# A change to a kernel

A Trainium2 kernel in raw Bass. Each change is traced through the code before it is run; then its result is given, and at the end why.

## The inputs

From the reference program:

~~~python
kernel_name = 'mk_xattn_seq_d4_seqx_r8_1d9a0a'
~~~

The reference program's inputs, by name, type and shape:

~~~text
x: float32 [16, 128, 256]
ctx_2048: float32 [16, 128, 256]
mask_1x1xSxS2_fc1: float32 [1, 1, 128, 128]
mask_Bx1xSxS2_ff1: float32 [16, 1, 128, 128]
L0_xattn_ln1_s: float32 [256]
L0_xattn_ln1_b: float32 [256]
L0_xattn_w_qkv: float32 [256, 768]
L0_xattn_b_qkv: float32 [768]
L0_xattn_w_ao: float32 [256, 256]
L0_xattn_b_ao: float32 [256]
L0_xattn_ln2_s: float32 [256]
L0_xattn_ln2_b: float32 [256]
L0_xattn_w_q: float32 [256, 256]
L0_xattn_b_q: float32 [256]
L0_xattn_w_kv: float32 [256, 512]
L0_xattn_b_kv: float32 [512]
L0_xattn_w_co: float32 [256, 256]
L0_xattn_b_co: float32 [256]
L0_xattn_ln3_s: float32 [256]
L0_xattn_ln3_b: float32 [256]
L0_xattn_w1: float32 [256, 1024]
L0_xattn_b1: float32 [1024]
L0_xattn_w2: float32 [1024, 256]
L0_xattn_b2: float32 [256]
L1_xattn_Wqkv0: float32 [3072, 128]
L1_xattn_Wqkv1: float32 [3072, 128]
L1_xattn_Winj0: float32 [3072, 128]
L1_xattn_Winj1: float32 [3072, 128]
L1_xattn_Wo: float32 [128, 1024]
L1_xattn_bo: float32 [128]
L1_xattn_r_w_bias: float32 [16, 64]
L2_xattn_Wq: float32 [16, 128]
L2_xattn_bq: float32 [16]
L2_xattn_Wk: float32 [16, 128]
L2_xattn_bk: float32 [16]
L2_xattn_Wv: float32 [128, 128]
L2_xattn_bv: float32 [128]
L3_xattn_theta_w: float32 [64, 128]
L3_xattn_theta_b: float32 [64]
L3_xattn_phi_w: float32 [64, 128]
L3_xattn_phi_b: float32 [64]
L3_xattn_g_w: float32 [64, 128]
L3_xattn_g_b: float32 [64]
L3_xattn_w_w: float32 [128, 64]
L3_xattn_w_b: float32 [128]
L3_xattn_bn_gamma: float32 [128]
L3_xattn_bn_beta: float32 [128]
L3_xattn_bn_mean: float32 [128]
L3_xattn_bn_var: float32 [128]
~~~

## The kernel

This version passes the check below. Parts that the changes do not touch are left out, as marked.

~~~python
from contextlib import ExitStack
import numpy as np
import concourse.bass as bass
from concourse import mybir
F32 = mybir.dt.float32
F32R = mybir.dt.float32r
ALU = mybir.AluOpType
ACT = mybir.ActivationFunctionType
AX = mybir.AxisListType
P = 128
B = 16
D = 256
# ... lines 13 to 21 left out
class Event:
    def __init__(self, ctx, nc, name, per, unit=1, credit=1):
        self.sem = ctx.enter_context(nc.semaphore(name))
        self.per, self.unit, self.credit = per * unit, unit, credit
    def at(self, i, k=0):
        return self.sem, (i + 1) * self.per + (k + 1) * self.unit
class Banks:
    def __init__(self, ctx, nc, tag, names, banks):
        n = len(banks)
        assert len(names) % n == 0
        self.place = {name: (k % n, k // n) for k, name in enumerate(names)}
# ... lines 33 to 37 left out
    def free(self, name, i):
        j, k = self.place[name]
        return self.out_ev[j].at(i, k - 1)
    def full(self, name, i):
        j, k = self.place[name]
        return self.full_ev[j].at(i, k)
# ... lines 44 to 46 left out
    def fills(self, name):
        return self.full_ev[self.place[name][0]].sem
    def reads(self, name):
        return self.out_ev[self.place[name][0]].sem
# ... lines 51 to 57 left out
ROWS = {n: k * D for k, n in enumerate(("bv0", "bao", "bcv", "bco", "b2", "bvpg"))}
def program(nc, x, ctx_in, ctxT, smask, cmask, cols_in, rows_in, wqkv_in, wao_in, wq_in, wkv_in, wco_in,
            w1_in, w2_in, wz_in, wi_in, wo_in, wqk2_in, wvpg_in, theta_in, ww_in, out, dbg=None, phases="ABC"):
    with ExitStack() as ctx:
# ... lines 62 to 64 left out
        xs = sb("xs", [P, B, D])
# ... lines 66 to 88 left out
        if dbg is not None:
            s_dbg = ctx.enter_context(nc.semaphore("s_dbg"))
            block = nc.Block()
            with block:
                @block.sync
                def _(sp):
                    sp.dma_start(dbg.rearrange("b p d -> p b d"), xs[:, :, :]).then_inc(s_dbg, 16)
                    sp.wait_ge(s_dbg, 16)
def layer0(nc, v):
    (psum, xs, ident, mean_w, cols, half_neg, col) = (v[n] for n in (
        "psum", "xs", "ident", "mean_w", "cols", "half_neg", "col"))
# ... lines 100 to 102 left out
    NB = 2
# ... lines 104 to 110 left out
    with ExitStack() as ctx:
# ... lines 112 to 116 left out
        def event(name, per, unit=1, credit=1):
            e = Event(ctx, nc, name, per, unit, credit)
# ... lines 119 to 170 left out
        PLACE = {name: (k % 2, k // 2) for k, (name, _) in enumerate(FILLED)}
# ... lines 172 to 176 left out
        def free(name, i):
            bank, k = PLACE[name]
            return lin_out[bank].at(i - OFF[name], k - 1)
        def full(name, i):
            bank, k = PLACE[name]
            return lin_full[bank].at(i - OFF[name], k)
# ... lines 183 to 195 left out
        def start(bank):
            order = [n for n, _ in FILLED if PLACE[n][0] == bank]
            return len(order) + next(g * len(order) + k for g in range(BODIES) for k, n in enumerate(order)
# ... lines 199 to 205 left out
        rstd_done = [event(f"rstd{k}_done", 1) for k in range(3)]
# ... lines 207 to 252 left out
        def of_pair(event, i, p, a, u, per=1):
# ... lines 254 to 260 left out
            return event.at(at[0], at[1] // per)
# ... lines 262 to 268 left out
        def early_inputs(s):
            return (ub[:, :, :] if s else xs[:, 0:NB, :]).rearrange("p b (c l) -> p c b l", c=2)
        block = ctx.enter_context(nc.Block())
        @block.sync
        def _(sp):
            for e in events:
                if e not in lin_full and e not in lin_out:
                    sp.nop().then_inc(e.sem, e.credit * e.per)
            for bank in range(2):
                sp.nop().then_inc(lin_full[bank].sem, start(bank))
                sp.nop().then_inc(lin_out[bank].sem, start(bank))
            def load_x(i):
                sp.dma_start(x_in[:, :, :], v["x"].rearrange("b s d -> s b d")[:, bass.ds(i * NB, NB), :])\
                    .then_inc(input_in.sem, 16)
            def load_ctx(i):
                sp.dma_start(cT[:, :, :], v["ctxT"].rearrange("(c p) t -> p c t", c=2)[:, :, bass.ds(i * TOK, TOK)])\
                    .then_inc(ctxT_in.sem, 16)
            def load_mask(i):
                sp.dma_start(cross_mul[:, :, :], v["cmask"].rearrange("b q k -> q b k")[:, bass.ds(i * NB, NB), :])\
# ... lines 288 to 292 left out
            def next_ctx(i):
                sp.wait_ge(*full("cv", i - 1))
# ... lines 295 to 313 left out
            for n, w in enumerate(raws):
# ... lines 315 to 324 left out
        def _(pool):
# ... lines 326 to 334 left out
            pool.affine_select(out=ident[:, :], in_=ident[:, :], compare_op=ALU.not_equal, fill=1.0, base=0,
                               pattern=[[-1, P]], channel_multiplier=1).then_inc(consts_made, 1)
            pool.affine_select(out=head_rows[:, :], in_=head_rows[:, :], compare_op=ALU.is_ge, fill=0.0, base=0,
                               pattern=[[-HD0, 8]], channel_multiplier=1).then_inc(ident_step, 1)
            pool.wait_ge(ident_step, 3)
            pool.affine_select(out=head_rows[:, :], in_=head_rows[:, :], compare_op=ALU.is_ge, fill=0.0,
# ... lines 341 to 343 left out
            def inverse_std(i, p, k):
# ... lines 345 to 348 left out
                pool.tensor_tensor(rstd[:, k, :], var_eps[:, k, :], half_neg[:, 0:NB], ALU.pow)\
                    .then_inc(rstd_done[k].sem, 1)
# ... lines 351 to 367 left out
            def early_rests():
                for n in (2, 3):
                    for k, (low, raw) in enumerate(zip(early(lows[n]), early(raws[n]))):
                        pool.wait_ge(early_hi, 4 * k + n + 1)
                        pool.tensor_tensor(low, raw, first_hi[:, n, 2 * k:2 * k + 2, :].bitcast(F32), ALU.subtract)
# ... lines 373 to 400 left out
        def _(pe):
            def bank(name, i):
                pe.wait_ge(*free(name, i))
# ... lines 404 to 422 left out
            def tokens_out(i, name, w, at, src, chunks, batches, g):
                ps = bank(name, i)
                for n, b in enumerate(batches):
# ... lines 426 to 439 left out
            def linear(i, g, name):
# ... lines 441 to 450 left out
                elif name == "q":
                    pe.wait_ge(*out("T0", i))
                    features_out(i, name, wqkv, 0, lnT[0], g)
                elif name == "k":
                    features_out(i, name, wqkv, D, lnT[0], g)
                elif name == "v":
                    tokens_out(i, name, wqkv, 2 * D, lnT[0], 2, both, g)
                elif name == "o":
                    tokens_out(i, name, wao, 0, oT[0], 2, both, g)
                elif name == "cq":
                    pe.wait_ge(*out("T1", i))
                    features_out(i, name, wq, 0, lnT[1], g)
                elif name == "ck":
                    pe.wait_ge(*ctxT_in.at(i))
                    features_out(i, name, wkv, 0, cT, g)
                elif name == "cv":
                    tokens_out(i, name, wkv, D, cT, 2, both, g)
                elif name == "co":
                    tokens_out(i, name, wco, 0, oT[1], 2, both, g)
                elif name[0] == "f":
# ... lines 471 to 474 left out
                elif g == R0 - 1:
# ... lines 476 to 578 left out
        def _(act):
            def affine(i, name, dsts, g):
                act.wait_ge(*full(name, i))
# ... lines 582 to 585 left out
            def hidden(i, g, f):
                name = f"f{f}"
                act.wait_ge(*full(name, i))
# ... lines 589 to 599 left out
            def read(i, g, name):
                if name[0] == "T":
                    k = int(name[1])
                    act.wait_ge(*full(("v", "cq", "f3")[k], i - 1))
                    affine(i, name, [(lnT[k][:, m, :], m, col("ln_b", 2 * k + m), col("ln_s", 2 * k + m))
                                     for m in range(2)], g)
                elif name in ("q", "cq"):
# ... lines 607 to 612 left out
                elif name in ("k", "ck"):
# ... lines 614 to 622 left out
            def copy_turned(a, i, u, ri, n):
# ... lines 624 to 627 left out
                nc.scalar.copy(ring_t[:, n % RE, :], turn_bank).then_inc(probsT_done.sem, 1)
            def early_rounding():
                act.wait_ge(l1_weights_in, 64)
                act.wait_ge(first_u_in, 16)
                for k in range(2):
                    for n, raw in enumerate(raws):
                        nc.scalar.copy(first_hi[:, n, 2 * k:2 * k + 2, :], early(raw)[k]).then_inc(early_hi, 1)
                    nc.scalar.copy(zu[0][:, k, :, :, :], early_inputs(k)).then_inc(early_zu_hi, 1)
# ... lines 636 to 691 left out
        def _(dve):
# ... lines 693 to 701 left out
            def normalise(i, p, k, src):
                dve.wait_ge(*rstd_done[k].at(i))
                dve.wait_ge(*full(f"T{k}", i - 1))
# ... lines 705 to 712 left out
            def spread_values(i, g, name, a, bias):
                if g == 0:
                    dve.wait_ge(vm_zeroed, a + 1)
                dve.wait_ge(*full(name, i))
# ... lines 717 to 723 left out
            def add_product(i, g, name, dst, src, k):
                dve.wait_ge(*full(name, i))
# ... lines 726 to 739 left out
            def gated(i, p, f):
                if f == 0:
                    dve.wait_ge(*full("y1", i - 1))
# ... lines 743 to 746 left out
            def output(i, g, b):
                name = f"y{b}"
                dve.wait_ge(*full(name, i))
                if b == 0:
                    dve.wait_ge(*residual_biased[2].at(i))
                read_out(name, nc.vector.scalar_tensor_tensor(
                    out=xs[:, bass.ds(i * NB + b, 1), :].rearrange("p a d -> p (a d)"), in0=lin(name)[:, 0:D],
                    scalar=0.5, in1=x_mlp[:, b, :], op0=ALU.mult, op1=ALU.add), g)
# ... lines 755 to 771 left out
            def divide(a, i, u, ri, n):
                b = u // QUAD
                dve.wait_ge(*pv_done.at(ri, n // QUAD))
                if u == 0:
                    dve.wait_ge(*(full("co", i - 1) if a else full("o", i - 1)))
# ... lines 777 to 816 left out
            def body(j, g):
# ... lines 818 to 831 left out
                pairs(output, -5, 0)
# ... lines 833 to 845 left out
                pairs(output, -5, 1)
# ... lines 847 to 884 left out
class Turns:
    def __init__(self, ctx, nc, tag, order, banks):
        self.place = {key: (k % 2, k // 2) for k, key in enumerate(order)}
# ... lines 888 to 892 left out
    def first(self, key):
        return self.place[key][1] == 0
    def free(self, key, i=0):
        j, k = self.place[key]
        assert k > 0
        return self.out_sem[j], k
    def full(self, key, i=0):
        j, k = self.place[key]
        return self.full_sem[j], k + 1
# ... lines 902 to 904 left out
    def fills(self, key):
        return self.full_sem[self.place[key][0]]
    def reads(self, key):
        return self.out_sem[self.place[key][0]]
# ... lines 909 to 911 left out
def third_stage(nc, v, ctx, late, joins):
    (psum, xs, ident, half_neg, col) = (v[n] for n in ("psum", "xs", "ident", "half_neg", "col"))
# ... lines 914 to 955 left out
    work = Turns(ctx, nc, "l2_work", order, [psum[:, 6 + j, :] for j in range(2)])
# ... lines 957 to 970 left out
    def sync(sp):
# ... lines 972 to 993 left out
        for n in range(HALVES):
            if n % 2 == 0 and n // 2 + 2 < ROUNDS:
                sp.wait_ge(*work.full(("b", n + 1)))
# ... lines 997 to 1030 left out
    def tensor(pe):
        mm = nc.tensor.matmul
        def take(key):
            if work.first(key):
                for w in joins["work_free"]:
                    pe.wait_ge(*w)
            else:
                pe.wait_ge(*work.free(key))
            return work.psum(key)
        def queries_keys(i):
# ... lines 1041 to 1047 left out
            for t in range(2):
                for b in range(G):
                    src = xs[:, i * G + b, :] if t == 0 else cg[i % 2][:, b, :]
                    last = mm(ps[b * QROWS:(b + 1) * QROWS, t * D:(t + 1) * D], wqk[:, t, :], src,
                              start=True, stop=True)
            last.then_inc(work.fills(("qk", i)), 1)
        def values(n, b):
# ... lines 1055 to 1059 left out
            last.then_inc(work.fills(key), 1)
# ... lines 1061 to 1075 left out
        def thetas(n):
# ... lines 1077 to 1080 left out
            last.then_inc(work.fills(("t", n)), 1)
        def gram(n):
# ... lines 1083 to 1089 left out
            last.then_inc(work.fills(("g", n)), 1)
# ... lines 1091 to 1107 left out
        def times_v(n):
# ... lines 1109 to 1112 left out
            elif n < HALVES - 1:
# ... lines 1114 to 1119 left out
        def heads(n):
# ... lines 1121 to 1124 left out
            last.then_inc(work.fills(("h", n)), 1)
# ... lines 1126 to 1152 left out
    def scalar(act):
        def read_queries_keys(i):
            act.wait_ge(*work.full(("qk", i)))
            if i > 0:
                act.wait_ge(scores_done, 4 * i)
            for t, bias in enumerate(("bq2", "bk2")):
                last = nc.scalar.activation(qk[:, t, :], work.psum(("qk", i))[:, t * D:(t + 1) * D], ACT.Identity,
                                            bias=col(bias))
            last.then_inc(work.reads(("qk", i)), 1)
# ... lines 1162 to 1171 left out
        def read_thetas(n):
            act.wait_ge(*work.full(("t", n)))
            if n > 0:
                act.wait_ge(maps_done, n)
            nc.scalar.activation(theta[:, :], work.psum(("t", n))[:, 0:D], ACT.Identity, bias=col("theta_b"))\
                .then_inc(work.reads(("t", n)), 1)
        def read_gram(n):
            act.wait_ge(*work.full(("g", n)))
            if n > 0:
                act.wait_ge(*work.full(("h", n - 1)))
            nc.scalar.activation(gT[:, :], work.psum(("g", n))[:, 0:CI], ACT.Identity, scale=1.0 / D)\
                .then_inc(work.reads(("g", n)), 1)
        def turned_out(n):
# ... lines 1185 to 1187 left out
            nc.scalar.copy(pT[:, 0, :], score_bank[n % 2][0]).then_inc(copied[0], 1)
        def read_heads(n):
            act.wait_ge(*work.full(("h", n)))
            if n > 1:
                act.wait_ge(maps_done, n - 1)
            nc.scalar.copy(hw[:, n % 2, :], work.psum(("h", n))[:, 0:P]).then_inc(work.reads(("h", n)), 1)
# ... lines 1194 to 1214 left out
    def vector(dve):
# ... lines 1216 to 1230 left out
        def read_values(n, b):
# ... lines 1232 to 1234 left out
            dve.wait_ge(*work.full(key))
            nc.vector.tensor_tensor(vpg[:, n % 2, b, :, :], work.psum(key).rearrange("p (j n) -> p j n", j=2),
                                    bvpg[:, :].unsqueeze(1).broadcast_to([P, 2, D]), ALU.add)\
                .then_inc(work.reads(key), 1)
        def add_x(n):
# ... lines 1240 to 1242 left out
            nc.vector.tensor_tensor(x2[:, n % 2, :, :], product(n), xs[:, 2 * n:2 * n + 2, :], ALU.add)\
                .then_inc(x2_made, 1)
        def output(n):
            if n == 0:
                dve.wait_ge(bn_step, 6)
            dve.wait_ge(maps_done, n + 1)
            dve.wait_ge(x2_biased, n + 1)
            if n >= 2:
                dve.wait_ge(out_written[n % 2], 16 * (n // 2))
            nc.vector.scalar_tensor_tensor(out=fin[:, n % 2, :, :], in0=last_map, scalar=bn[:, 2:3],
                                           in1=x2b[:, n % 2, :, :], op0=ALU.mult, op1=ALU.add).then_inc(out_made, 1)
        def step(n):
            more = n + 1 < HALVES
            if not more:
                turned_out(n)
                add_x(n)
                output(n - 1)
# ... lines 1260 to 1266 left out
            if n > 0:
                output(n - 1)
# ... lines 1269 to 1286 left out
def layers123(nc, v):
    (sb_, psum, xs, ident, mean_w, half_neg, col) = (v[n] for n in (
        "sb", "psum", "xs", "ident", "mean_w", "half_neg", "col"))
    (wz0_raw, wz1_raw, wi0_raw, wi1_raw, wzl0, wzl1, wil0, wil1, zu, first_hi) = (v[n] for n in (
        "wz0_raw", "wz1_raw", "wi0_raw", "wi1_raw", "wzl0", "wzl1", "wil0", "wil1", "zu", "first_hi"))
    NB = 2
# ... lines 1293 to 1297 left out
    with ExitStack() as ctx:
# ... lines 1299 to 1303 left out
        def event(name, per, unit=1):
            e = Event(ctx, nc, "l1_" + name, per, unit)
            events.append(e)
            return e
        def place(name, shape):
            with nc.sbuf_tensor(name + "_raw", shape, F32) as raw:
                pass
            return raw, sb(name, shape, F32R)
        late = {}
        def high(name, tenants):
            with ExitStack() as later:
                for n, *shape in tenants:
                    late[n] = later.enter_context(nc.sbuf_tensor(n, [P, *shape], F32))
            return sb(name, [P, 3 * NQ], F32R)
        wo_raw, wol = place("wol", [P, PAIRS, P])
        wz = [[high(f"wzh{c}", LATE_3[c]) for c in range(2)], [wzl0, wzl1]]
        wi = [[high(f"wih{c}", LATE_3[2 + c]) for c in range(2)], [wil0, wil1]]
        wo = [sb("woh", [P, PAIRS, P], F32R), wol]
        q = [sb(f"q{p}", [P, 2, NB, P], F32R) for p in ("h", "l")]
        k = [sb(f"k{p}", [P, 2, NB, P], F32R) for p in ("h", "l")]
        vs = sb("vs", [P, 2, NB, 2, 4 * HD1])
        prob = sb("prob", [P, RE, 2, BANK])
        pT = sb("pT", [P, NB, 2, BANK])
        aT = [sb(f"aT{p}", [P, 2, NB, D], F32R) for p in ("h", "l")]
        ub = v["ub"]
        y, ysq = (sb(f"l1_{n}", [P, NB, D]) for n in ("y", "ysq"))
        neg_max = sb("l1_neg_max", [P, RE, 2, 2])
        z_sum = sb("l1_z_sum", [P, RE, 2, 2])
        z_inv = sb("l1_z_inv", [P, RE, 2, 2])
        var_eps = sb("l1_var_eps", [P, 4])
        rstd = sb("l1_rstd", [P, 4])
        diag = ysq[:, :, :].rearrange("p b (h c) -> p (b h) c", h=2)
        score_bank = [[psum[:, 2 * b + h, :] for h in range(2)] for b in range(NB)]
        pv_bank = psum[:, 4, :]
        wo_bank = psum[:, 5, :]
# ... lines 1339 to 1344 stand in the diff
            if PARTS[n][0] == "v":
                return w[:, 2 * NQ + int(PARTS[n][1]) * D:2 * NQ + (int(PARTS[n][1]) + 1) * D]
            at = int(PARTS[n][2]) * P
            return w[:, 0:2 * NQ].rearrange("p (t c) -> p t c", t=2)[:, :, at:at + P]
        def rounded(name):
            n = "v" + name[1] if name[0] == "v" else "qk" + name[1]
            if n not in PARTS:
# ... lines 1352 to 1357 stand in the diff
                at = 2 * NQ + int(name[1]) * D
                return first_hi[:, 2 * s + c, 2:4, :].rearrange("p t c -> p (t c)") if (wp, name[1]) == (0, "0") \
                    else w[:, at:at + D]
            at = "qk".index(name[0]) * NQ + int(name[1]) * P
            return first_hi[:, 2 * s + c, "qk".index(name[0]), :] if (wp, name[1]) == (0, "0") else w[:, at:at + P]
        wo_hi, wo_lo, wo_in_place = (w[:, :, :].rearrange("p h o -> p (h o)") for w in (*wo, wo_raw))
        wo_in = sem("l1_wo_in")
        hi_made, z_lo_made, i_lo_made, wo_hi_made, wo_lo_made = (sem(n) for n in (
            "weights_hi_made", "z_weights_lo_made", "i_weights_lo_made", "wo_hi_made", "wo_lo_made"))
        z_hi_later, i_hi_later, lo_later = (sem(n) for n in (
            "z_weights_hi_later", "i_weights_hi_later", "weights_lo_later"))
        FILLS = [("q1", "k1", "v0b1"), ("q2", "k2", "v1b0"), ("q3", "k3", "v1b1", "mean"),
                 ("q4", "k4", "v2b0", "var"), ("q5", "k5", "v2b1"), ("q6", "k6", "v3b0", "inv0"),
                 ("q7", "k7", "inv1", "v3b1"), ("q0+", "k0+", "v0b0+")]
        T_Y, T_READ, T_DIAG, T_ZU = 1, 3, 4, 6
        AHEAD = ["q0", "k0", "v0b0"]
        names = AHEAD + [n for fills in FILLS for n in fills if n[-1] != "+"]
        made = [n for n in names if n[0] in "qkv" and n != "var"]
        split = [n for n in made if n[0] in "qk"]
        work = Banks(ctx, nc, "l1_work", names, [psum[:, 6 + j, :] for j in range(2)])
        events += work.full_ev + work.out_ev
        work_hi = event("work_hi", len(split))
        u_in = event("u_in", 1, 16)
        zu_hi = event("zu_hi", 2)
        zu_lo = event("zu_lo", 2)
        scores_done, max_done, exp_done, z_inv_done, probs_done, turned = (event(n, 2 * STEPS) for n in (
            "scores_done", "max_done", "exp_done", "z_inv_done", "probs_done", "turned"))
        copied = [event(f"pT{h}_copied", STEPS) for h in range(2)]
        pv_done = event("pv_done", PAIRS)
        aT_hi = event("aT_hi", PAIRS)
        aT_lo = event("aT_lo", PAIRS)
        wo_done = event("wo_done", PAIRS)
        y_done = event("y_done", 1)
        centred = event("centred", 1)
        squared = event("squared", 1)
        rstd_done = event("rstd_done", 1)
        diagonal = event("diagonal", 1)
        joins = {"work_free": [work.out(n, R1 - 1) for n in names[-2:]], "product_free": y_done.at(R1),
                 "scores_free": tuple(tuple(copied[h].at(R1 - 1, STEPS - NB + b) for h in range(2)) for b in range(NB))}
        work3, HALVES, sync3, gpsimd3, tensor3, scalar3, vector3 = third_stage(nc, v, ctx, late, joins)
        def fills(i, t, last):
            found = []
            for n in FILLS[t]:
                if n[-1] != "+":
                    found.append((n, i))
                elif not last:
                    found.append((n[:-1], i + 1))
            return found
        def is_made(name):
            return name in made
        def tile_of(name):
            if name[0] == "v":
                return vs[:, int(name[1]) % 2, int(name[3]), :, :].rearrange("p c f -> p (c f)")
            return [w[:, :, :, :].rearrange("p c b l -> p (c b l)") for w in (q if name[0] == "q" else k)]
        def behind(i, n, by):
            return (i, n - by) if n >= by else (i - 1, n - by + PAIRS)
        def rounds(eng, body, tail):
            for i in range(R1):
                body(i, first=i == 0, last=i == R1 - 1)
            tail(R1)
# ... lines 1418 to 1425 stand in the diff
            sp.dma_start(wo_raw[:, :, :], v["wo_in"].rearrange("(h r) o -> r h o", r=P)).then_inc(wo_in, 16)
            for i in range(1, R1):
                sp.wait_ge(*zu_lo.at(i - 1, 1))
                load_u(i)
            sync3(sp)
        @block.gpsimd
        def _(pool):
            def norm(i, t, h):
                pool.wait_ge(*z_inv_done.at(i, 2 * t + h))
                e = prob[:, t % RE, h, :].rearrange("p (t c) -> p t c", t=2)
                pool.tensor_tensor(e, e, z_inv[:, t % RE, h, :].unsqueeze(2).broadcast_to([P, 2, D]), ALU.mult)\
                    .then_inc(probs_done.sem, 1)
            scale_and_shift, norms3, bias3 = gpsimd3(pool)
            def inverse_std(i, name, bank=work):
                pool.wait_ge(*bank.out(name, i))
                pool.tensor_tensor(rstd[:, :], var_eps[:, :], half_neg[:, 0:4], ALU.pow).then_inc(rstd_done.sem, 1)
            def rest_part(n):
                for m, (hi, lo, raw) in enumerate(tensors[2:4]):
                    pool.wait_ge(hi_made, len(tensors) * n + m + 3)
                    pool.tensor_tensor(part(lo, n), part(raw, n), part(hi, n).bitcast(F32), ALU.subtract)\
# ... lines 1446 to 1452 stand in the diff
                for n in range(PAIRS):
                    for b in range(NB):
                        for h in range(2):
                            norm(i, NB * n + b, h)
# ... lines 1457 to 1463 stand in the diff
                norms3(0)
                for n in range(HALVES):
                    if n + 1 < HALVES:
                        norms3(n + 1)
                    if n == 1:
                        inverse_std(i, ("var",), work3)
                    bias3(n)
            for n in range(AT_ONCE):
                rest_part(n)
            pool.wait_ge(wo_hi_made, 1)
            pool.tensor_tensor(wo_lo, wo_in_place, wo_hi.bitcast(F32), ALU.subtract).then_inc(wo_lo_made, 1)
            rounds(pool, body, tail)
        @block.tensor
        def _(pe):
            mm = nc.tensor.matmul
            def project(i, name):
                ps = work.psum(name)
                if i == 0:
                    for w in rounded(name):
                        pe.wait_ge(*w)
                pe.wait_ge(*work.free(name, i))
                pe.wait_ge(*zu_lo.at(i, 1))
                for c in range(2):
                    o = ps[:, c * D:(c + 1) * D]
                    for s in range(2):
                        for wp, xp in ((0, 0), (0, 1), (1, 0)):
                            flags = {"start": (s, wp, xp) == (0, 0, 0), "stop": (s, wp, xp) == (1, 1, 0)}
                            w = columns(s, wp, c, name)
                            if name[0] in "qk":
# ... lines 1493 to 1495 left out
                last.then_inc(work.fills(name), 1)
# ... lines 1497 to 1536 left out
                            at = (2 * (n % 2) + h) * HD1
                            last = mm(pv_bank[h * HD1:(h + 1) * HD1, b * D:(b + 1) * D],
                                      vs[:, n // 2 % 2, b, kt, at:at + HD1], pT[:, b, h, kt * D:(kt + 1) * D],
                                      start=kt == 0, stop=kt == 1)
                last.then_inc(pv_done.sem, 1)
            def times_wo(i, pair):
                pe.wait_ge(*aT_lo.at(i, pair))
                if pair == 0:
                    pe.wait_ge(*y_done.at(i))
                for wp, ap in ((0, 0), (0, 1), (1, 0)):
                    last = mm(wo_bank, wo[wp][:, pair, :], aT[ap][:, pair % 2, :, :].rearrange("p b d -> p (b d)"),
                              start=(pair, wp, ap) == (0, 0, 0), stop=(pair, wp, ap) == (PAIRS - 1, 1, 0))
                last.then_inc(wo_done.sem, 1)
            queries_keys3, values3, scores3, step3, end3 = tensor3(pe)
            def mean(i, name, bank=work):
                pe.wait_ge(*bank.free(name, i))
                pe.wait_ge(*y_done.at(i))
                mm(bank.psum(name), mean_w[:, :], y[:, :, :].rearrange("p b d -> p (b d)"),
                   start=True, stop=True).then_inc(bank.fills(name), 1)
            def variance(i, name, bank=work):
                pe.wait_ge(*bank.free(name, i))
                pe.wait_ge(*squared.at(i))
                for j in range(4):
                    last = mm(bank.psum(name)[:, j:j + 1], ysq[:, j // 2, j % 2 * P:(j % 2 + 1) * P],
                              mean_w[:, 0:1], start=True, stop=True)
                last.then_inc(bank.fills(name), 1)
            def spread(i, name, b, bank=work):
                pe.wait_ge(*bank.free(name, i))
                pe.wait_ge(*diagonal.at(i))
                for j in range(2):
# ... lines 1567 to 1576 stand in the diff
                        variance(r, name)
                    else:
                        spread(r, name, int(name[3]))
            def body(i, first, last):
                for n in range(PAIRS):
                    f = fills(i, n, last)
                    scores(i, n, 0)
# ... lines 1584 to 1600 stand in the diff
                    values3(0, 1)
            def tail(i):
                times_v(i - 1, PAIRS - 2)
                turn(i - 1, PAIRS - 1, 0)
                turn(i - 1, PAIRS - 1, 1)
                times_wo(i - 1, PAIRS - 2)
                scores3(0)
                values3(1, 0)
                times_v(i - 1, PAIRS - 1)
                values3(1, 1)
                times_wo(i - 1, PAIRS - 1)
                for n in range(HALVES):
                    step3(n)
                    if n == 0:
                        mean(i, ("mean",), work3)
                    if n == 1:
                        variance(i, ("var",), work3)
                    if n == 2:
                        spread(i, ("inv0",), 0, work3)
                        spread(i, ("inv1",), 1, work3)
                end3()
            for name in AHEAD:
                project(0, name)
            rounds(pe, body, tail)
        @block.scalar
        def _(act):
            def exponentials(i, n, b, h):
                t = NB * n + b
                act.wait_ge(*max_done.at(i, 2 * t + h))
# ... lines 1630 to 1633 left out
                                                bias=neg_max[:, t % RE, h, qt:qt + 1],
                                                accum_out=z_sum[:, t % RE, h, qt:qt + 1])
                last.then_inc(exp_done.sem, 1)
            def copy_turned(i, n, b):
                act.wait_ge(*turned.at(i, 2 * (NB * n + b)))
                act.wait_ge(*pv_done.at(i, n - 1))
                nc.scalar.copy(pT[:, b, 0, :], score_bank[b][0]).then_inc(copied[0].sem, 1)
            def round_heads(i, n):
                act.wait_ge(*pv_done.at(i, n))
                act.wait_ge(*wo_done.at(i, n - 2))
                nc.scalar.copy(aT[0][:, n % 2, :, :].rearrange("p b d -> p (b d)"), pv_bank).then_inc(aT_hi.sem, 1)
            def round_work(i, name):
                act.wait_ge(*work.full(name, i))
                if name[0] == "q":
                    nc.scalar.activation(tile_of(name)[0], work.psum(name), ACT.Identity,
                                         bias=col("rwb", int(name[1]))).then_inc(work_hi.sem, 1)
                else:
                    nc.scalar.activation(tile_of(name)[0], work.psum(name), ACT.Identity, scale=SCALE)\
                        .then_inc(work_hi.sem, 1)
            def round_z(i):
                if not isinstance(i, int) or i > 0:
                    act.wait_ge(*work.full("v3b1", i - 1))
                nc.scalar.copy(zu[0][:, 0, :, :, :], xs[:, bass.ds(i * NB, NB), :].rearrange(
                    "p b (c l) -> p c b l", c=2)).then_inc(zu_hi.sem, 1)
            def round_u(i):
                act.wait_ge(*u_in.at(i - 1))
                nc.scalar.copy(zu[0][:, 1, :, :, :], ub[:, :, :].rearrange("p b (c l) -> p c b l", c=2))\
                    .then_inc(zu_hi.sem, 1)
            def round_part(n):
# ... lines 1663 to 1670 stand in the diff
                    exponentials(i, n, 0, 0)
                    exponentials(i, n, 0, 1)
                    if n >= 2 or not first:
                        round_heads(*behind(i, n, 2))
                    if f:
                        round_work(f[0][1], f[0][0])
                    exponentials(i, n, 1, 0)
                    if n >= 1 or not first:
                        copy_turned(*behind(i, n, 1), 0)
                    exponentials(i, n, 1, 1)
                    if f:
                        round_work(f[1][1], f[1][0])
                    if n >= 1 or not first:
                        copy_turned(*behind(i, n, 1), 1)
                    if n == T_ZU and not last:
                        round_z(i + 1)
                        round_u(i + 1)
                    if first:
                        for m in IN_TURN[n]:
                            round_later(m)
            read_queries_keys3, exponentials3, step3, end3 = scalar3(act)
            def tail(i):
                read_queries_keys3(0)
                round_heads(i - 1, PAIRS - 2)
                copy_turned(i - 1, PAIRS - 1, 0)
                copy_turned(i - 1, PAIRS - 1, 1)
                exponentials3(0, 0)
                round_heads(i - 1, PAIRS - 1)
                exponentials3(0, 1)
# ... lines 1700 to 1705 left out
            for n in range(1, AT_ONCE):
                round_part(n)
            act.wait_ge(wo_in, 16)
            nc.scalar.copy(wo_hi, wo_in_place).then_inc(wo_hi_made, 1)
            rounds(act, body, tail)
        @block.vector
        def _(dve):
# ... lines 1713 to 1726 left out
            def rest_heads(i, n):
                dve.wait_ge(*aT_hi.at(i, n))
                hi, lo = (w[:, n % 2, :, :].rearrange("p b d -> p (b d)") for w in aT)
                nc.vector.tensor_tensor(lo, pv_bank, hi.bitcast(F32), ALU.subtract).then_inc(aT_lo.sem, 1)
            def rest_work(i, name):
                if name[0] == "v":
                    dve.wait_ge(*work.full(name, i))
                    nc.vector.tensor_copy(tile_of(name), work.psum(name)).then_inc(work.reads(name), 1)
                    return
                dve.wait_ge(*work_hi.at(i, split.index(name)))
                hi, lo = tile_of(name)
                if name[0] == "q":
                    nc.vector.scalar_tensor_tensor(out=lo, in0=work.psum(name), scalar=col("rwb", int(name[1])),
                                                   in1=hi.bitcast(F32), op0=ALU.add, op1=ALU.subtract)\
                        .then_inc(work.reads(name), 1)
                else:
                    nc.vector.scalar_tensor_tensor(out=lo, in0=work.psum(name), scalar=SCALE, in1=hi.bitcast(F32),
                                                   op0=ALU.mult, op1=ALU.subtract).then_inc(work.reads(name), 1)
            def rest_z(i):
                dve.wait_ge(*zu_hi.at(i, 0))
                z = xs[:, bass.ds(i * NB, NB), :].rearrange("p b (c l) -> p c b l", c=2)
                nc.vector.tensor_tensor(zu[1][:, 0, :, :, :], z, zu[0][:, 0, :, :, :].bitcast(F32), ALU.subtract)\
                    .then_inc(zu_lo.sem, 1)
            def rest_u(i):
                dve.wait_ge(*zu_hi.at(i, 1))
                nc.vector.tensor_tensor(zu[1][:, 1, :, :, :], ub[:, :, :].rearrange("p b (c l) -> p c b l", c=2),
                                        zu[0][:, 1, :, :, :].bitcast(F32), ALU.subtract).then_inc(zu_lo.sem, 1)
            def residual(i):
                dve.wait_ge(*wo_done.at(i - 1, PAIRS - 1))
                for b in range(NB):
                    last = nc.vector.scalar_tensor_tensor(
                        out=y[:, b, :], in0=wo_bank[:, b * D:(b + 1) * D], scalar=col("bo"),
                        in1=xs[:, bass.ds((i - 1) * NB + b, 1), :].rearrange("p a d -> p (a d)"),
                        op0=ALU.add, op1=ALU.add)
                last.then_inc(y_done.sem, 1)
            maxima3, inverse_sums3, read_values3, step3, end3 = vector3(dve)
            def centre(i, name, bank=work):
                dve.wait_ge(*bank.full(name, i))
                yy = y[:, :, :].rearrange("p b d -> p (b d)")
                nc.vector.tensor_tensor(yy, yy, bank.psum(name), ALU.subtract).then_inc(bank.reads(name), 1)
                dve.wait_ge(*bank.out(name, i))
                nc.vector.tensor_tensor(ysq[:, :, :], y[:, :, :], y[:, :, :], ALU.mult).then_inc(squared.sem, 1)
            def read_variance(i, name, bank=work):
                dve.wait_ge(*bank.full(name, i))
                nc.vector.tensor_scalar(var_eps[:, :], bank.psum(name)[:, 0:4], EPS, None, ALU.add)\
                    .then_inc(bank.reads(name), 1)
            def make_diagonal(i):
                dve.wait_ge(*rstd_done.at(i))
                for j in range(4):
# ... lines 1776 to 1785 stand in the diff
                    dve.wait_ge(hi_made, len(tensors) * n + m + 1)
                    nc.vector.tensor_tensor(part(lo, n), part(raw, n), part(hi, n).bitcast(F32), ALU.subtract)\
                        .then_inc(z_lo_made, 1)
            def round_later(n):
                for hi, lo, raw in tensors[2:4]:
                    nc.vector.tensor_copy(part(hi, n), part(raw, n)).then_inc(i_hi_later, 1)
            def rests(found, first):
# ... lines 1793 to 1804 stand in the diff
                    maxima(i, n, 0, 0)
                    maxima(i, n, 0, 1)
                    maxima(i, n, 1, 0)
                    maxima(i, n, 1, 1)
                    inverse_sums(i, n, 0, 0)
                    inverse_sums(i, n, 0, 1)
                    if n >= 2 or not first:
                        rest_heads(*behind(i, n, 2))
                    rests(f[0:1], first)
                    if n >= 1 or not first:
                        copy_turned(*behind(i, n, 1), 0)
                    inverse_sums(i, n, 1, 0)
                    rests(f[1:2], first)
                    inverse_sums(i, n, 1, 1)
                    if n >= 1 or not first:
                        copy_turned(*behind(i, n, 1), 1)
# ... lines 1821 to 1833 stand in the diff
                read_values3(0, 0)
                copy_turned(i - 1, PAIRS - 1, 0)
                read_values3(0, 1)
                copy_turned(i - 1, PAIRS - 1, 1)
                maxima3(0, 0)
                maxima3(0, 1)
                inverse_sums3(0, 0)
                read_values3(1, 0)
                rest_heads(i - 1, PAIRS - 1)
                inverse_sums3(0, 1)
                read_values3(1, 1)
                residual(i)
                for n in range(HALVES):
                    step3(n)
                    if n == 0:
                        centre(i, ("mean",), work3)
                    if n == 1:
                        read_variance(i, ("var",), work3)
                    if n == 2:
                        make_diagonal(i)
                        output(i, ("inv0",), 0, bank=work3)
                        output(i, ("inv1",), 1, bank=work3)
                end3()
            rest_part(0)
            for name in AHEAD[:2]:
                rest_work(0, name)
            for n in range(1, AT_ONCE):
# ... lines 1861 to 1867 stand in the diff
    L0, L1, L2, L3 = ((lambda n, p=p: a[p + n]) for p in ("L0_xattn_", "L1_xattn_", "L2_xattn_", "L3_xattn_"))
    def quarters(x):
        return np.tile(np.concatenate([x, np.zeros_like(x)], axis=-1), 4)
    def padded(w):
        return np.concatenate([w, np.zeros_like(w)], axis=1)
    flat = {"ln_s": [L0("ln1_s"), L0("ln2_s"), L0("ln3_s")], "ln_b": [L0("ln1_b"), L0("ln2_b"), L0("ln3_b")],
            "bq0": [L0("b_qkv")[0:D]], "bk0": [L0("b_qkv")[D:2 * D]], "bcq": [L0("b_q")], "bck": [L0("b_kv")[0:D]],
            "b1": [L0("b1")], "bo": [L1("bo")], "rwb": [L1("r_w_bias").reshape(-1)], "bq2": [quarters(L2("bq"))],
            "bk2": [quarters(L2("bk"))], "theta_b": [L3("theta_b")] * 2, "w_b": [L3("w_b")], "gamma": [L3("bn_gamma")],
            "beta": [L3("bn_beta")], "bn_mean": [L3("bn_mean")], "bn_var": [L3("bn_var")]}
    cols = np.zeros((P, NCOLS), np.float32)
    for name, (at, n) in COLS.items():
        vec = np.concatenate(flat[name])
        if vec.size < P:
            vec = np.concatenate([vec, np.zeros(P - vec.size, np.float32)])
        cols[:, at:at + n] = vec.reshape(n, P).T
    rows = np.concatenate([L0("b_qkv")[2 * D:], L0("b_ao"), L0("b_kv")[D:], L0("b_co"), L0("b2"),
                           L2("bv"), L3("phi_b"), L3("g_b")])
    arrays = {
        "x": a["x"], "ctx_in": a["ctx_2048"], "ctxT": a["ctx_2048"].reshape(B * P, D).T,
        "smask": a["mask_1x1xSxS2_fc1"].reshape(P, P), "cmask": a["mask_Bx1xSxS2_ff1"].reshape(B, P, P),
        "cols_in": cols, "rows_in": rows,
        "wqkv_in": L0("w_qkv"), "wao_in": L0("w_ao"), "wq_in": L0("w_q"), "wkv_in": L0("w_kv"),
        "wco_in": L0("w_co"), "w1_in": L0("w1"), "w2_in": L0("w2"),
        "wz_in": np.concatenate([L1("Wqkv0").T, L1("Wqkv1").T]),
        "wi_in": np.concatenate([L1("Winj0").T, L1("Winj1").T]),
        "wo_in": L1("Wo").T,
        "wqk2_in": np.concatenate([padded(L2("Wq").T), padded(L2("Wk").T)], axis=1),
        "wvpg_in": np.concatenate([L2("Wv").T, L3("phi_w").T, L3("g_w").T], axis=1),
# ... lines 1897 to 1910 left out
~~~

## The check

Each version is built for the chip and then run in the instruction-level simulator with its race detector on. The run must end, and the outputs must be finite and agree with the reference within bounds. A version can fail by a data race, a semaphore race, a deadlock, NaN or inf, wrong values, a read of memory that it has not written, or a refusal by the build. The simulator fills memory that was never written with NaN and refuses most reads of bytes that still belong to an earlier tile. The race detector takes semaphore waits and drains, with what follows from them, as order. Queue order serves between TensorE's matmuls and transposes, except in the row-tile case below; on another engine it does not order a compute instruction's write after an earlier compute instruction's read, whatever the distance. It also counts as data races, when nothing orders them, two engines on one PSUM bank and 32-partition quadrant, reads included; two matmuls from different row tiles of one tiling mode into one bank and quadrant; and two Pool instructions in which different Q7 cores both read or both write the same 16 partitions, the cores being counted from each operand's start partition. A wait on an engine's compute instruction covers its earlier compute instructions. Most reads of SBUF or PSUM bytes last written under another tensor's name are refused, padding included.

## Change 1, to the kernel above

~~~diff
--- before.py
+++ after.py
@@ -1339,6 +1339,7 @@
         PARTS = ["qk1", "qk2", "v1", "qk3", "qk4", "v2", "qk5", "qk6", "v3", "qk7"]
         AT_ONCE = 2
         IN_TURN = [(2, 3), (4,), (5,), (6,), (7, 8), (9,), (), ()]
+        ALL_BY_ACT = 2
         tensors = ((wz[0][0], wz[1][0], wz0_raw), (wz[0][1], wz[1][1], wz1_raw),
                    (wi[0][0], wi[1][0], wi0_raw), (wi[0][1], wi[1][1], wi1_raw))
         def part(w, n):
@@ -1352,6 +1353,11 @@
                 return ()
             k = PARTS.index(n) + 1
             return ((z_lo_made, 2 * k), (i_lo_made, 2 * k)) if k <= AT_ONCE else ((lo_later, 4 * (k - AT_ONCE)),)
+        def hi_later(n, m):
+            by_act = m < 2 or n == ALL_BY_ACT
+            same = [(k, j) for k in range(AT_ONCE, len(PARTS)) for j in range(len(tensors))
+                    if (j < 2 or k == ALL_BY_ACT) == by_act]
+            return (z_hi_later if by_act else i_hi_later), same.index((n, m)) + 1
         def columns(s, wp, c, name):
             w = (wz, wi)[s][wp][c]
             if name[0] == "v":
@@ -1418,8 +1424,9 @@
         block = ctx.enter_context(nc.Block())
         @block.sync
         def _(sp):
+            done = (zu_hi, zu_lo, y_done, squared, rstd_done, diagonal)
             for e in events:
-                sp.nop().then_inc(e.sem, 2 * e.per if e in (zu_hi, zu_lo) else e.per)
+                sp.nop().then_inc(e.sem, 2 * e.per if e in done else e.per)
             def load_u(i):
                 sp.dma_start(ub[:, :, :], v["ctx_in"].rearrange("b p d -> p b d")[:, bass.ds(i * NB, NB), :])\
                     .then_inc(u_in.sem, 16)
@@ -1446,7 +1453,7 @@
                         .then_inc(i_lo_made, 1)
             def rest_later(n):
                 for m, (hi, lo, raw) in enumerate(tensors):
-                    pool.wait_ge((z_hi_later, i_hi_later)[m // 2], 2 * (n - AT_ONCE) + m % 2 + 1)
+                    pool.wait_ge(*hi_later(n, m))
                     pool.tensor_tensor(part(lo, n), part(raw, n), part(hi, n).bitcast(F32), ALU.subtract)\
                         .then_inc(lo_later, 1)
             def body(i, first, last):
@@ -1457,7 +1464,7 @@
                     if first:
                         for m in IN_TURN[n]:
                             rest_later(m)
-                    if n == T_READ:
+                    if n == T_READ and not first:
                         inverse_std(i, "var")
             def tail(i):
                 scale_and_shift()
@@ -1567,10 +1574,13 @@
                     last = mm(bank.psum(name)[:, j * P:(j + 1) * P], mean_w[:, :],
                               diag[:, 2 * b + j, :], start=True, stop=True)
                 last.then_inc(bank.fills(name), 1)
-            def fill(found):
+            def fill(found, first):
                 for name, r in found:
                     if is_made(name):
                         project(r, name)
+                    elif first:
+                        pe.wait_ge(*work.free(name, r))
+                        pe.nop().then_inc(work.fills(name), 1)
                     elif name == "mean":
                         mean(r, name)
                     elif name == "var":
@@ -1584,17 +1594,17 @@
                     scores(i, n, 1)
                     if n >= 2 or not first:
                         times_v(*behind(i, n, 2))
-                    fill(f[0:1])
+                    fill(f[0:1], first)
                     if n >= 1 or not first:
                         turn(*behind(i, n, 1), 0)
-                    fill(f[1:2])
+                    fill(f[1:2], first)
                     if first and n == 2:
                         pe.wait_ge(wo_lo_made, 1)
                     if n >= 2 or not first:
                         times_wo(*behind(i, n, 2))
                     if n >= 1 or not first:
                         turn(*behind(i, n, 1), 1)
-                    fill(f[2:])
+                    fill(f[2:], first)
                 if last:
                     queries_keys3(0)
                     values3(0, 0)
@@ -1663,8 +1673,9 @@
                 for hi, lo, raw in tensors:
                     nc.scalar.copy(part(hi, n), part(raw, n)).then_inc(hi_made, 1)
             def round_later(n):
-                for hi, lo, raw in tensors[0:2]:
-                    nc.scalar.copy(part(hi, n), part(raw, n)).then_inc(z_hi_later, 1)
+                for m, (hi, lo, raw) in enumerate(tensors):
+                    if m < 2 or n == ALL_BY_ACT:
+                        nc.scalar.copy(part(hi, n), part(raw, n)).then_inc(z_hi_later, 1)
             def body(i, first, last):
                 for n in range(PAIRS):
                     f = fills(i, n, last)
@@ -1776,10 +1787,10 @@
                     last = nc.vector.tensor_scalar(diag[:, j, :], ident[:, :], rstd[:, j:j + 1], float(P),
                                                    ALU.mult, ALU.mult)
                 last.then_inc(diagonal.sem, 1)
-            def output(i, name, b, first=False, bank=work):
+            def output(i, name, b, bank=work):
                 dve.wait_ge(*bank.full(name, i))
                 ps = bank.psum(name)[:, 0:D]
-                to = y[:, b, :] if first else xs[:, bass.ds((i - 1) * NB + b, 1), :].rearrange("p a d -> p (a d)")
+                to = xs[:, bass.ds((i - 1) * NB + b, 1), :].rearrange("p a d -> p (a d)")
                 nc.vector.tensor_tensor(to, y[:, b, :], ps, ALU.mult).then_inc(bank.reads(name), 1)
             def rest_part(n):
                 for m, (hi, lo, raw) in enumerate(tensors[0:2]):
@@ -1793,12 +1804,15 @@
                 for name, r in found:
                     if is_made(name):
                         rest_work(r, name)
+                    elif first:
+                        dve.wait_ge(*work.full(name, r))
+                        dve.nop().then_inc(work.reads(name), 1)
                     elif name == "mean":
                         centre(r, name)
                     elif name == "var":
                         read_variance(r, name)
                     else:
-                        output(r, name, int(name[3]), first)
+                        output(r, name, int(name[3]))
             def body(i, first, last):
                 for n in range(PAIRS):
                     f = fills(i, n, last)
@@ -1821,13 +1835,14 @@
                     rests(f[2:], first)
                     if first:
                         for m in IN_TURN[n]:
-                            round_later(m)
+                            if m != ALL_BY_ACT:
+                                round_later(m)
                     if n == T_Y and not first:
                         residual(i)
                     if n == T_ZU and not last:
                         rest_z(i + 1)
                         rest_u(i + 1)
-                    if n == T_DIAG:
+                    if n == T_DIAG and not first:
                         make_diagonal(i)
             def tail(i):
                 rest_heads(i - 1, PAIRS - 2)
@@ -1861,7 +1876,6 @@
                 rest_part(n)
             for name in AHEAD[2:]:
                 rest_work(0, name)
-            nc.vector.memset(y[:, :, :], 0.0).then_inc(y_done.sem, 1)
             rounds(dve, body, tail)
 def layout(inputs):
     a = {n: np.asarray(x) for n, x in inputs.items()}
~~~

### Trace

1. The hunks in order.
   - `ALL_BY_ACT = 2` is a new constant.
   - `hi_later(n, m)` is new and maps a weight part to `z_hi_later` or `i_hi_later` with a count.
   - The sync credits of `y_done`, `squared`, `rstd_done` and `diagonal` go from `e.per` to `2 * e.per`.
   - Pool `rest_later` uses `hi_later`.
   - Pool `inverse_std(i, "var")` is skipped in round 0.
   - PE `fill` takes `first`. In round 0 it replaces mean, var, inv0 and inv1 by a wait on `work.free` and a nop on `work.fills`.
   - The three calls of `fill` pass `first`.
   - ACT `round_later` writes all four hi tensors for part 2.
   - DVE `output` loses its `first` target.
   - DVE `rests` replaces the same four names by a wait on `work.full` and a nop on `work.reads`.
   - DVE skips `round_later(2)` and skips `make_diagonal` in round 0.
   - The DVE memset of `y` with its `y_done` increment is removed.

2. Weight counts. `AT_ONCE` is 2 and `PARTS` has 10 entries, so k runs 2..9. The ACT list is (2,0),(2,1),(2,2),(2,3),(3,0),(3,1),(4,0)..., numbered 1,2,3,4,5,6,7. ACT runs `IN_TURN[0] = (2, 3)`, so it makes four increments for part 2, then two for part 3, all on `z_hi_later`. The DVE list is (3,2),(3,3),(4,2)... as 1,2,3, and DVE skips 2 and makes two increments for part 3. Last part, n=9: ACT counts 17 and 18, DVE counts 13 and 14. Both agree with the loops. Each semaphore has one incrementing engine.

3. Data of part 2. Pool subtracts in place (`wo_raw`-style raw/lo pairs) only after `pool.wait_ge(*hi_later(n, m))`, so for (2,2) after `z_hi_later` reaches 3, which is ACT's third copy. ACT's read of `wi0_raw` part 2 is thus before Pool's overwrite. Has ACT a right to the raw i weights? `round_part` in the same block already has ACT copy `for hi, lo, raw in tensors`, all four. `part(…, 2)` is the v1 columns, disjoint from parts being written by others. PE reads the hi part after `((lo_later, 4 * (k - AT_ONCE)),)`: for "v1", k=3 and the wait is 4, Pool's fourth increment, each behind its hi copy. That closes the operand.

4. Could the move of part 2 block ACT? ACT does it at the end of n=0, with no wait inside. PE first wants v1 for `v1b0` in `FILLS[1]`. Pool's `rest_later(2)` follows its norms of n=0. Nothing of n=1 is needed first, so no cycle arises.

5. Names and banks of `work`. The list is q0 0, k0 1, v0b0 2, q1 3, k1 4, v0b1 5, q2 6, k2 7, v1b0 8, q3 9, k3 10, v1b1 11, mean 12, q4 13, k4 14, v2b0 15, var 16, q5 17, k5 18, v2b1 19, q6 20, k6 21, v3b0 22, inv0 23, q7 24, k7 25, inv1 26, v3b1 27. That is 28 names, 14 per bank. Mean, var and inv1 lie on bank slot 0, inv0 on slot 1. In round 0 each still has one increment of fills and one of reads, so every later count stands.

6. Does the PE nop's increment race with the matmul before it on the same semaphore? The Trainium skill's PSUM page says that an increment on a trailing nop can fire while a matmul is in flight. For mean, the preceding fill on slot 0 is k3. Before the nop stands `pe.wait_ge(*work.free(name, r))`, met by DVE's read of k3, which waited on `work_hi`, which ACT raised after `work.full("k3")`. So the k3 matmul is complete and every waiter on its full value has passed. The same holds for var after k4, inv0 after k6 and inv1 after q7. Closed by the free wait.

7. The DVE nop. `dve.wait_ge(*work.full(name, r))` is met only by the PE nop, which followed the previous reader's increment. So increments of the out semaphore are ordered, and no wait on an earlier value can be met by the nop.

8. Does someone rely on those increments covering earlier work? A nop does not cover an engine's in-flight work.
   - PE needs DVE's v1b1 copy at n=4. q4 (13, slot 1) waits for its read directly.
   - v2b0 (15) is covered by q5 and v3b0 (22) by q7.
   - v3b1 (27) is covered by k0 of the next round.
   - k3, k4, k6 and q7 are covered by the free wait that PE keeps before each nop.
   - ACT's `round_z` waits on full of "v3b1", a real projection.
   - After inv1's nop, q0 of round 1 writes slot 0. Its last reader, of q7, was already waited for before the nop.
   No cover is lost in these uses.

9. `y_done`. `at(i)` is i+2. PE `times_wo(0, 0)` waits for 2, given by the sync credit alone now. `residual(1)` brings 3 = `at(1)`. It waits on `wo_done.at(0, PAIRS - 1)`, which follows that PE wait, so it cannot meet the wait for 2. With residuals 1..R1, the end is R1+2 = `y_done.at(R1)`, as `joins` needs.

10. `squared`, `rstd_done`, `diagonal`. Credit 2, then one increment per round from round 1: `at(1)` is 3, reached only by the credit plus round 1's own instruction. A middle round 4 gives 2+4 = 6 = `at(4)`. The tail's `centre`, `inverse_std` and `make_diagonal` give R1+2. Producers and waiters both skip round 0: `variance` and `spread` are replaced by nops, Pool by `n == T_READ and not first`, DVE by `n == T_DIAG and not first`. No surplus arises that lets a wait pass early. `e in done` compares objects of a class without its own equality, so it picks exactly these events.

11. Memory never written. With the memset gone, who reads `y` first? `mean(1)` at n=2 of round 1, after `y_done.at(1)`, so after `residual(1)` at n=1 wrote both batches. `ysq` is first written by `centre(1)` and read after `squared.at(1)`. `var_eps` is written by `read_variance(1)` before Pool's wait on out of "var". `rstd` and `diag` follow. Round 0's results only went to `y`, which `residual(1)` rewrote, so values are unaffected.

12. Waits lost with the removed blocks. DVE's `rstd_done.at(0)` at n=4 ordered it behind Pool's norms up to n=3, and PE's spreads were behind DVE's diagonal. These occurred at single points of a round, while the `prob` and `z_inv` rings turn every pair. The waits of `scores`, `maxima` and `inverse_sums` are in left-out lines, so their ring guards cannot be read directly. What is printed shows the chain norm, `probs_done`, turn, `turned`, copy, `pv_done`, independent of the removed ones.

13. Calls. `fills(0, 7, last)` yields ("q0", 1), which `is_made` sends to `project`, not to the nop branch. `output(i, ("inv0",), 0, bank=work3)` matches the new signature, and so does `output(r, name, int(name[3]))`. The tail calls do not use `fill` or `rests`. No extra space, and ACT's fp32-to-F32R copy is the form it already issues.

14. No fault is found. The riskiest new access is the nop increment on a semaphore shared with in-flight matmuls. It is closed by `pe.wait_ge(*work.free(name, r))` directly before it. What remains open is only an order in the left-out ring waits that the removed round 0 work might have supplied. The forecast is a pass.

Verdict before the run: it passes the check (chance of passing: 87 in 100).

### Result

The version passed the check.

## Why change 1 passed

A near version failed with a semaphore race:

~~~text
SemaphoreRace: Pool (I-5727) waits for semaphore $171 i_weights_hi_later >= 1, which can be met by Activation (I-14329) (incremented it to 1) and also by DVE (I-16413) (incremented it to 3), DVE (I-16414) (incremented it to 4): on hardware the wait may pass after either.
~~~

From that version to this one:

~~~diff
--- before.py
+++ after.py
@@ -1354,4 +1354,9 @@
             k = PARTS.index(n) + 1
             return ((z_lo_made, 2 * k), (i_lo_made, 2 * k)) if k <= AT_ONCE else ((lo_later, 4 * (k - AT_ONCE)),)
+        def hi_later(n, m):
+            by_act = m < 2 or n == ALL_BY_ACT
+            same = [(k, j) for k in range(AT_ONCE, len(PARTS)) for j in range(len(tensors))
+                    if (j < 2 or k == ALL_BY_ACT) == by_act]
+            return (z_hi_later if by_act else i_hi_later), same.index((n, m)) + 1
         def columns(s, wp, c, name):
             w = (wz, wi)[s][wp][c]
@@ -1449,5 +1454,5 @@
             def rest_later(n):
                 for m, (hi, lo, raw) in enumerate(tensors):
-                    pool.wait_ge((z_hi_later, i_hi_later)[m // 2], 2 * (n - AT_ONCE) + m % 2 + 1)
+                    pool.wait_ge(*hi_later(n, m))
                     pool.tensor_tensor(part(lo, n), part(raw, n), part(hi, n).bitcast(F32), ALU.subtract)\
                         .then_inc(lo_later, 1)
@@ -1671,5 +1676,5 @@
                 for m, (hi, lo, raw) in enumerate(tensors):
                     if m < 2 or n == ALL_BY_ACT:
-                        nc.scalar.copy(part(hi, n), part(raw, n)).then_inc((z_hi_later, i_hi_later)[m // 2], 1)
+                        nc.scalar.copy(part(hi, n), part(raw, n)).then_inc(z_hi_later, 1)
             def body(i, first, last):
                 for n in range(PAIRS):
~~~

The easiest thing to break was the split of part 2. ACT now rounds all four tensors of that part, while DVE rounds tensors 2 and 3 of every later part.

In the near version, ACT's copies for (2,2) and (2,3) went to `i_hi_later` through `(z_hi_later, i_hi_later)[m // 2]`, and DVE's copies for (3,2) and (3,3) went there too. No printed wait orders DVE's `round_later(3)` after ACT's copies. The message shows the result: Pool's wait for `i_hi_later >= 1` can be met by Activation's increment to 1 or by DVE's to 3 and 4. If DVE counted first, Pool could subtract before ACT had written its hi part. The rule, that a wait may not be met by one engine's increment and also by another engine's unordered ones in its place, comes from the message.

Here `.then_inc(z_hi_later, 1)` keeps all of ACT's `round_later` copies on one semaphore, and DVE alone raises `i_hi_later`. `hi_later` counts the same way. (2,2) waits for `z_hi_later` 3, (3,0) for 5, and (3,2) for `i_hi_later` 1. The last part waits for 17 and 18, and for 13 and 14.

The round 0 nops stay safe through `pe.wait_ge(*work.free(name, r))`. The doubled credit of `y_done` meets `y_done.at(0)`, which is 2, without the memset.

The trace in hindsight. Step 2 decided it: its counts 1 to 18 and 1 to 14, and "Each semaphore has one incrementing engine", are what the near version lacked. Steps 5 to 10 recount correctly.

Step 11 is false in "Round 0's results only went to `y`": the removed work also wrote `ysq`, `var_eps`, `rstd` and `diag`. Each is rewritten in round 1 before its read, so its conclusion stands.

Step 3's in-place raw/lo pairs were a guess, since those allocations are left out. Step 12 also says too much with "What is printed shows the chain": the body of `turn`, with its wait and its increment of `turned`, and the DVE's `copy_turned` are left out, so only parts of that chain are printed. Step 12 rested on left-out ring waits in `scores`, `maxima` and `inverse_sums`; the pass settles for the checker that the removed round 0 waits were not needed. Behaviour on a chip was not run.

To carry over. When part of a producer's work moves to another engine, check that each increment of a semaphore the consumer waits on is counted by the wait, or is ordered after the wait or after the increments that it counts, and recount every wait from the new list of increments.
